# A change to a kernel

A Trainium2 kernel in Tile for eight cores. Each change is traced through the code before it is run; then its result is given, and at the end why.

## The inputs

From the reference program:

~~~python
kernel_name = 'mk_xattn_ffn_d1_seqx_r4_d8befa'
~~~

The reference program's inputs, by name, type and shape, before any split over the cores:

~~~text
x: bfloat16 [8, 256, 512]
ctx_2048: bfloat16 [8, 256, 512]
L0_xattn_time_decay: bfloat16 [512]
L0_xattn_time_first: bfloat16 [512]
L0_ffn_gate_w: bfloat16 [8, 512]
L0_ffn_w1: bfloat16 [8, 512, 2048]
L0_ffn_b1: bfloat16 [8, 2048]
L0_ffn_w2: bfloat16 [8, 2048, 512]
L0_ffn_b2: bfloat16 [8, 512]
~~~

## The kernel

This version passes the check below.

~~~python
import concourse.bass as bass
import concourse.tile as tile
from concourse import mybir
from concourse.masks import make_identity
from concourse.libnrt import get_dma_mask_from_physical, logical_to_physical_core_id, PhysicalAddress
F32 = mybir.dt.float32
BF16 = mybir.dt.bfloat16
F16 = mybir.dt.float16
U32 = mybir.dt.uint32
ACT = mybir.ActivationFunctionType
ALU = mybir.AluOpType
AX = mybir.AxisListType
EPS = 1e-5
UMAX = 75.0
SHIFT = 38.0
PRE = 4
W1_CHUNKS = [[(4, 4), (8, 4), (12, 4)]] * 2
TINY = 1e-12
N_ENG = 8
PIECES = [(0, 0, 256), (1, 256, 256), (0, 256, 256), (1, 0, 128), (1, 128, 128)]
AREAS = [(0, 0, 256, (0,)), (1, 256, 256, (1,)), (0, 256, 256, (2,)), (1, 0, 256, (3, 4))]
def input_shard_spec():
    m = ("core_a", "core_b", "hbm")
    return {"x": (m, None, None), "ctx_2048": (m, None, None)}
def _engines(mask, n):
    bits = [e for e in range(16) if mask >> e & 1][:n]
    assert len(bits) == n
    return sum(1 << e for e in bits)
class Pinned:
    def __init__(self, tc, eng):
        self.tc, self.eng = tc, eng
    def __getattr__(self, name):
        f = getattr(self.eng, name)
        return lambda *a, **k: self.tc.keep_in_program_order(f(*a, **k))
def kernel(tc, ins, outs):
    nc = tc.nc
    x, ctx = ins["x"], ins["ctx_2048"]
    td, tf = ins["L0_xattn_time_decay"], ins["L0_xattn_time_first"]
    gw, w1, b1 = ins["L0_ffn_gate_w"], ins["L0_ffn_w1"], ins["L0_ffn_b1"]
    w2, b2 = ins["L0_ffn_w2"], ins["L0_ffn_b2"]
    out = outs[0]
    with tc.sbuf_pool(name="sb", bufs=1) as sb, tc.sbuf_pool(name="wk", bufs=2) as wk:
        every = sb.tile([1, 8, 8], F32, name="every")
        gat = [sb.tile([128, 8, n], BF16, name=f"gat{i}") for i, (_, _, n, _) in enumerate(AREAS)]
        with tc.collective(
            replica_groups=[list(range(8))],
            shared_outs=[every[:], *[t[:] for t in gat]],
            sems=8,
        ) as cc:
            body(tc, nc, cc, sb, wk, every, gat, x, ctx, td, tf, gw, w1, b1, w2, b2, out)
def body(tc, nc, cc, sb, wk, every, gat, x, ctx, td, tf, gw, w1, b1, w2, b2, out):
    P = 128
    xt = sb.tile([P, 2, 512], BF16, name="xt")
    vt = sb.tile([P, 2, 512], BF16, name="vt")
    tdu = sb.tile([8, P], BF16, name="tdu")
    gwt = sb.tile([8, 512], BF16, name="gwt")
    b1t = sb.tile([P, P], BF16, name="b1t")
    pre = [sb.tile([P, 8, 4, 2 * P], BF16, name=f"pre{i}", tag=f"pre{i}") for i in range(2)]
    xv = x[0].rearrange("(p a) c -> p a c", p=P)
    nc.sync.dma_start(out=xt[:, 0], in_=xv[:, 0])
    nc.scalar.dma_start(out=xt[:, 1], in_=xv[:, 1])
    nc.scalar.preload_act_table_set("natural_log_exp_and_others")
    nc.sync.dma_start(out=tdu[0:4, :], in_=td.rearrange("(g p) -> g p", p=P))
    nc.scalar.dma_start(out=tdu[4:8, :], in_=tf.rearrange("(g p) -> g p", p=P))
    nc.sync.dma_start(out=vt[:], in_=ctx[0].rearrange("(p a) c -> p a c", p=P))
    def load_pre(i, e0, n):
        return nc.sync.dma_start(
            out=pre[i][:, e0 : e0 + n],
            in_=w1[e0 : e0 + n, :, i * 2 * P : (i + 1) * 2 * P].rearrange("e (kc p) f -> p e kc f", p=P),
        )
    for e in range(0, 8, 2):
        load_pre(0, e, 2)
        if e == 0:
            nc.sync.dma_start(out=gwt[:], in_=gw[:, :])
        if e == 2:
            nc.sync.dma_start(out=b1t[:], in_=b1.rearrange("e (f p) -> (e f) p", p=P))
    for e, n in ((0, 2), (2, 2), (4, 1)):
        load_pre(1, e, n)
    V, S, G_, T = (Pinned(tc, e) for e in (nc.vector, nc.scalar, nc.gpsimd, nc.tensor))
    idb = sb.tile([P, P], BF16, name="idb")
    make_identity(nc, idb[:])
    b2r = sb.tile([P, 2, 512], BF16, name="b2r")
    G_.memset(b2r[:], 0.0)
    idh = sb.tile([P, P], F16, name="idh")
    V.tensor_copy(idh[:], idb[:])
    eps = sb.tile([P, 1], F32, name="eps")
    V.memset(eps[:], EPS)
    ones = sb.tile([P, P], BF16, name="ones")
    V.memset(ones[:], 1.0)
    h_tok = sb.tile([P, 2, 512], F32, name="h_tok")
    hnT = sb.tile([P, 4, 256], BF16, name="hnT")
    L = sb.tile([P, 2, 8], F32, name="L")
    b1T = sb.tile([P, P], F32, name="b1T")
    sel = sb.tile([1, 8], U32, name="sel")
    with tc.psum_pool(name="ps1", bufs=1) as ps1:
        AB = sb.tile([P, 4, 2, 130], BF16, name="AB")
        G_.memset(AB[:, :, 1, 0:1], TINY)
        st = sb.tile([P, 3, 6], F32, name="st")
        mv = sb.tile([P, 2, 2], F32, name="mv")
        rstd = sb.tile([P, 2], F32, name="rstd")
        xn = sb.tile([P, 2, 512], F16, name="xn")
        xT = [ps1.tile([P, 2, 256], BF16, name=f"xT{i}", tag=t) for i, t in enumerate(("xT", "hL"))]
        vT = [ps1.tile([P, 2, 256], BF16, name=f"vT{i}", tag=t) for i, t in enumerate(("vT", "hK1"))]
        xS = sb.tile([P, 4, 256], BF16, name="xS")
        vS = sb.tile([P, 4, 256], BF16, name="vS")
        tdT = ps1.tile([P, 8], BF16, name="tdT", tag="kT1")
        def early(n, tag, src):
            e = ps1.tile([P, 256], F32, name="early", tag=tag)
            for _ in range(n):
                T.matmul(e[:, 0 : src.shape[-1]], idb[:], src, start=True, stop=True)
        early(6, "m1", idb[:])
        for a in range(2):
            for g in range(4):
                T.transpose(xT[g // 2][:, g % 2, a * P : (a + 1) * P], xt[:, a, g * P : (g + 1) * P], idb[:])
        T.transpose(tdT[:], tdu[:], idb[0:8, 0:8])
        early(3, "m1", xt[:, 0, 0:256])
        def v_in(i):
            for g in range(2):
                for a in range(2):
                    c = (2 * i + g) * P
                    T.transpose(vT[i][:, g, a * P : (a + 1) * P], vt[:, a, c : c + P], idb[:])
        def norm(a, g):
            c = slice(g * 256, g * 256 + 256)
            V.tensor_scalar(
                xn[:, a, c], xt[:, a, c], mv[:, a, 0:1], rstd[:, a : a + 1], ALU.subtract, ALU.mult
            )
        kT = [ps1.tile([P, 256], F16, name=f"kT{g}", tag=f"kT{g}")[:] for g in range(2)]
        k23 = ps1.tile([P, 2, 256], F16, name="k23", tag="hK0")
        kT.extend((k23[:, 0], k23[:, 1]))
        def k_in(g, a):
            T.transpose(kT[g][:, a * P : (a + 1) * P], xn[:, a, g * P : (g + 1) * P], idh[:])
        par = sb.tile([P, 4], F32, name="par")
        eu = sb.tile([P, 4], F32, name="eu")
        ed = sb.tile([P, 4], F32, name="ed")
        dec = sb.tile([P, 4], F32, name="dec")
        dec2 = sb.tile([P, 4], F32, name="dec2")
        def moments(a, c):
            V.bn_aggr(mv[:, a], st[:, c])
            S.activation(rstd[:, a : a + 1], mv[:, a, 1:2], ACT.Ln, bias=eps[:])
        def rsqrt(a):
            S.activation(rstd[:, a : a + 1], rstd[:, a : a + 1], ACT.Exp, scale=-0.5)
        V.bn_stats(st[:, 0], xt[:, 0])
        V.bn_stats(st[:, 1], xt[:, 1, 0:P])
        moments(0, slice(0, 1))
        rsqrt(0)
        V.bn_stats(st[:, 2], xt[:, 1, P:512])
        V.tensor_scalar(par[:], tdT[:, 4:8], -UMAX, UMAX, ALU.max, ALU.min)
        S.activation(ed[:], tdT[:, 0:4], ACT.Exp)
        moments(1, slice(1, 3))
        S.activation(dec[:], ed[:], ACT.Exp, scale=-1.0)
        rsqrt(1)
        S.activation(eu[:], par[:], ACT.Exp)
        v_in(0)
        norm(0, 0)
        k_in(0, 0)
        k_in(1, 0)
        norm(0, 1)
        norm(1, 0)
        k_in(2, 0)
        k_in(3, 0)
        k_in(0, 1)
        k_in(1, 1)
        v_in(1)
        nmr = sb.tile([P, 1], F32, name="nmr")
        V.scalar_tensor_tensor(nmr[:], mv[:, 1, 0:1], -1.0, rstd[:, 1:2], ALU.mult, ALU.mult)
        V.tensor_copy(xS[:, 2:4], xT[1][:])
        ru = sb.tile([P, 4], F32, name="ru")
        D = sb.tile([P, 4, P], BF16, name="D")
        DD = sb.tile([P, 4, P], BF16, name="DD")
        def diag(m, w, g, n):
            G_.affine_select(
                out=m[:, g : g + n], in_=w[:, g : g + n].unsqueeze(2).to_broadcast([P, n, P]),
                compare_op=ALU.is_equal, fill=0.0, base=0, pattern=[[0, n], [-1, P]], channel_multiplier=1,
            )
        diag(DD, dec, 0, 2)
        G_.tensor_scalar(ru[:], par[:], 0.0, None, ALU.max)
        diag(D, eu, 0, 2)
        diag(DD, dec, 2, 2)
        G_.tensor_tensor(dec2[:], dec[:], dec[:], ALU.mult)
        diag(D, eu, 2, 2)
        S.copy(xS[:, 0:2], xT[0][:])
        S.activation(
            xn[:, 1, 256:512], xt[:, 1, 256:512], ACT.Identity, bias=nmr[:], scale=rstd[:, 1:2]
        )
        S.copy(vS[:, 0:2], vT[0][:])
        yT = sb.tile([P, 4, 256], BF16, name="yT")
        gT = sb.tile([P, 4, 17], BF16, name="gT")
        G_.memset(gT[:, :, 16:17], 1.0)
        st2 = sb.tile([P, 2, 6], F32, name="st2")
        M = sb.tile([P, 4], F32, name="M")
        bia = sb.tile([P, 4], F32, name="bia")
        F1 = sb.tile([P, 4, 256], BF16, name="F1")
        t1 = sb.tile([P, 4, 256], BF16, name="t1")
        r = sb.tile([P, 4, 256], BF16, name="r")
        lden = sb.tile([P, 4, 256], F32, name="lden", tag="lden")
        def k_max(g):
            V.reduce_max(M[:, g : g + 1], kT[g], axis=AX.X, negate=True)
        def k_bias(g, n=1):
            V.scalar_tensor_tensor(
                bia[:, g : g + n], M[:, g : g + n], SHIFT, ru[:, g : g + n], ALU.add, ALU.subtract
            )
        def k_exp(g):
            S.activation(F1[:, g], kT[g], ACT.Exp, bias=bia[:, g : g + 1])
            if g > 0:
                G_.tensor_tensor(t1[:, g], F1[:, g], vS[:, g], ALU.mult)
        cP = {}
        cT = {(0, 1): "kT0", (1, 1): "kT1", (0, 0): "vT", (1, 0): "kT0", (2, 1): "kT1", (3, 1): "hK0", (2, 0): "kT0", (3, 0): "kT1"}
        def pair(g, i, src):
            cP[g, i] = ps1.tile([P, P], F32, name=f"cP{g}{i}", tag=cT[g, i])
            T.matmul(cP[g, i][:], DD[:, g], src[:, g, 0:P], start=True, stop=False)
            T.matmul(cP[g, i][:], idb[:], src[:, g, P : 2 * P], start=False, stop=True)
        def scan(g, i):
            V.tensor_tensor_scan(
                AB[:, g, i, 1 : P + 1], dec2[:, g : g + 1].to_broadcast([P, P]), cP[g, i][:], 0.0, ALU.mult, ALU.add
            )
        def ahead(dst, g, src):
            T.matmul(dst[:], D[:, g], src[:, g], start=True, stop=False)
            T.matmul(dst[:, P : 2 * P], idb[:], src[:, g, 0:P], start=False, stop=False)
        def rest(dst, g, i):
            T.matmul(dst[:, 0:P], idb[:], AB[:, g, i, 0:P], start=False, stop=False)
            T.matmul(dst[:, P : 2 * P], DD[:, g], AB[:, g, i, 0:P], start=False, stop=True)
        dn, nm = [None] * 4, [None] * 4
        def den0(g):
            dn[g] = ps1.tile([P, 256], F32, name=f"den{g}", tag=("hL", "hK1", "vT", "hK1")[g])
            ahead(dn[g], g, F1)
        def den1(g):
            rest(dn[g], g, 1)
            S.activation(lden[:, g], dn[g][:], ACT.Ln)
        def inv(g):
            S.activation(r[:, g], lden[:, g], ACT.Exp, scale=-1.0)
        def num0(g):
            nm[g] = ps1.tile([P, 256], F32, name=f"num{g}", tag=("m1", "hL", "hK0", "kT0")[g])
            ahead(nm[g], g, t1)
        def num1(g):
            rest(nm[g], g, 0)
        def y(g):
            V.tensor_tensor(yT[:, g], nm[g][:], r[:, g], ALU.mult)
        hK, hX = [], []
        def logit(src, g, first=False, last=False, halves=(0, 1)):
            for a in halves:
                T.matmul(
                    ST[:, a], src[:, g, a * P : (a + 1) * P], gT[:, g],
                    start=(first and a == 0), stop=(last and a == 1),
                )
        def h_add(g, halves=(0, 1)):
            for a in halves:
                T.matmul(
                    (hK, hX)[g // 2][a][:, g % 2 * P : (g % 2 + 1) * P],
                    yT[:, g, a * P : (a + 1) * P], idb[:], start=False, stop=(g % 2 == 1),
                )
        def x_part(i, a, tag):
            h = ps1.tile([P, 256], F32, name=f"h{i}{a}", tag=tag)
            T.matmul(h[:], idb[:], xt[:, a, i * 256 : (i + 1) * 256], start=True, stop=False)
            return h
        k_in(2, 1)
        k_in(3, 1)
        gP = ps1.tile([P, 4, 8], BF16, name="gP", tag="m1")
        for g in range(4):
            T.transpose(gP[:, g], gwt[:, g * P : (g + 1) * P], idb[0:8, 0:8])
        early(2, "hL", xt[:, 0, 0:256])
        gTb = sb.tile([P, 4, 8], BF16, name="gTb")
        k_max(0)
        k_max(1)
        k_bias(0)
        k_bias(1)
        V.reduce_max(M[:, 2:4], k23[:], axis=AX.X, negate=True)
        k_exp(0)
        k_exp(1)
        S.copy(gTb[:], gP[:])
        pair(0, 1, F1)
        V.tensor_tensor(t1[:, 0], F1[:, 0], vS[:, 0], ALU.mult)
        k_bias(2, 2)
        scan(0, 1)
        S.copy(vS[:, 2:4], vT[1][:])
        G_.tensor_scalar(AB[:, :, 0, 0:1], vS[:, :, 0:1], TINY, None, ALU.mult)
        gm = ps1.tile([P, 8], F32, name="gm", tag="m1")
        gmS = sb.tile([P, 1, 8], F32, name="gmS")
        k_exp(2)
        den0(0)
        pair(1, 1, F1)
        scan(1, 1)
        pair(0, 0, t1)
        scan(0, 0)
        for g in range(4):
            T.matmul(gm[:], ones[:], gTb[:, g], start=(g == 0), stop=(g == 3))
        S.mul(gmS[:, 0], gm[:], 1.0 / 512)
        hK.append(x_part(0, 0, "xT"))
        k_exp(3)
        g32 = sb.tile([P, 4, 8], F32, name="g32")
        den1(0)
        den0(1)
        pair(1, 0, t1)
        scan(1, 0)
        den1(1)
        pair(2, 1, F1)
        scan(2, 1)
        num0(0)
        num1(0)
        pair(3, 1, F1)
        scan(3, 1)
        den0(2)
        inv(0)
        inv(1)
        pair(2, 0, t1)
        scan(2, 0)
        y(0)
        den1(2)
        den0(3)
        den1(3)
        inv(2)
        inv(3)
        pair(3, 0, t1)
        scan(3, 0)
        num0(1)
        num1(1)
        y(1)
        G_.tensor_tensor(g32[:], gTb[:], gmS[:].to_broadcast([P, 4, 8]), ALU.subtract)
        G_.tensor_copy(gT[:, :, 0:8], g32[:])
        G_.tensor_tensor(gT[:, :, 8:16], g32[:], gT[:, :, 0:8], ALU.subtract)
        num0(2)
        num1(2)
        num0(3)
        num1(3)
        hK.append(x_part(0, 1, "m1"))
        h_add(0)
        h_add(1)
        hX.append(x_part(1, 0, "kT1"))
        n3 = nm[3]
        y(2)
        ST = ps1.tile([P, 2, 17], F32, name="ST", tag="hL")
        h_add(2, (0,))
        hX.append(x_part(1, 1, "vT"))
        for a in (0, 1):
            c = slice(a * P, (a + 1) * P)
            V.tensor_tensor(yT[:, 3, c], n3[:, c], r[:, 3, c], ALU.mult)
            h_add(3, (a,))
            if a == 0:
                h_add(2, (1,))
        hq = sb.tile([P, 2], F32, name="hq")
        junk = sb.tile([P, 2, 256], BF16, name="junk")
        def square(c):
            S.activation(
                junk[:, c], (hK, hX)[c][1][:], ACT.Square, scale=512**-0.5, accum_out=hq[:, c : c + 1]
            )
        square(0)
        V.bn_stats(st2[:, 0], hK[0][:])
        square(1)
        for g in range(4):
            logit(xS, g, first=(g == 0))
            logit(yT, g, last=(g == 3))
        V.bn_stats(st2[:, 1], hX[0][:])
        warm = ps1.tile([P, 256], F32, name="warm", tag="hK1")
        b1P = ps1.tile([P, P], BF16, name="b1P", tag="kT0")
        for i in range(7):
            T.matmul(warm[:], idb[:], xt[:, 0, 0:256], start=True, stop=True)
            if i == 4:
                T.transpose(b1P[:], b1t[:], idb[:])
        mv2 = sb.tile([P, 3], F32, name="mv2")
        rs2 = sb.tile([P, 2], F32, name="rs2")
        stS = sb.tile([P, 2, 17], F32, name="stS")
        ns = sb.tile([P, 1], F32, name="ns")
        S.activation(ns[:], ST[:, 1, 16:17], ACT.Square, scale=1.0 / 512)
        S.copy(stS[:], ST[:])
        S.mul(mv2[:, 0:1], ST[:, 1, 16:17], 1.0 / 512)
        Lr = sb.tile([P, 2, 8], F32, name="Lr")
        G_.tensor_tensor(Lr[:], stS[:, :, 0:8], stS[:, :, 8:16], ALU.add)
        qe = sb.tile([P, 1], F32, name="qe")
        V.bn_aggr(mv2[:, 1:3], st2[:])
        V.scalar_tensor_tensor(qe[:], hq[:, 0:1], EPS, hq[:, 1:2], ALU.add, ALU.add)
        S.activation(rs2[:, 1:2], mv2[:, 2:3], ACT.Ln, bias=eps[:])
        S.activation(rs2[:, 0:1], ns[:], ACT.Ln, scale=-1.0, bias=qe[:])
        sent = S.activation(rs2[:], rs2[:], ACT.Exp, scale=-0.5)
        S.copy(b1T[:], b1P[:])
        ls = ps1.tile([1, 8], F32, name="ls", tag="hK0")
        for a in range(2):
            T.matmul(ls[:], rs2[:, 1 - a : 2 - a], Lr[:, a], start=(a == 0), stop=(a == 1))
        for a in range(2):
            G_.tensor_scalar(L[:, a], Lr[:, a], rs2[:, 1 - a : 2 - a], None, ALU.mult)
        hn = sb.tile([P, 2, 512], BF16, name="hn")
        def hn_part(c, o, n):
            V.tensor_scalar(
                hn[:, 0, c * 256 + o : c * 256 + n], (hK, hX)[c][0][:, o:n], mv2[:, 1:2], rs2[:, 1:2],
                ALU.subtract, ALU.mult,
            )
        nmr2 = sb.tile([P, 2], F32, name="nmr2")
        V.scalar_tensor_tensor(nmr2[:], mv2[:, 0:2], -1.0, rs2[:], ALU.mult, ALU.mult)
        mine = sb.tile([1, 8], F32, name="mine")
        hn_part(0, 0, 64)
        V.tensor_copy(mine[:], ls[:])
        tc.add_manual_dep(
            load_pre(1, 5, 3).ins, sent.ins.name,
            mybir.DependencyInfo(mybir.DependencyClass.Sync, mybir.DependencyReason.DATA),
            reason="the logits go first",
        )
        for c in range(2):
            hn_part(c, 64 - 64 * c, (256, P)[c])
            S.activation(
                hn[:, 1, c * 256 : (c + 1) * 256], (hK, hX)[c][1][:], ACT.Identity, bias=nmr2[:, 0:1], scale=rs2[:, 0:1]
            )
        S.activation(hn[:, 0, 384:512], hX[0][:, P : 2 * P], ACT.Identity, bias=nmr2[:, 1:2], scale=rs2[:, 1:2])
        inc = cc.remote_dma_broadcast_einops(
            every[:], mine[:], remote_sem=cc.sems[0], repeat="R p f -> S p R f", local_sem=cc.sems[6]
        )
        cc.wait_inc(
            cc.sems[6], nc.gpsimd.remote_dma_broadcast_local_sem_inc,
            acquire_for_writing=[mine[:]], block_collective=True,
        )
        cc.wait_inc(cc.sems[0], inc, acquire=[every[:]])
        hnP = [ps1.tile([P, 2, 256], BF16, name=f"hnP{i}", tag=t) for i, t in enumerate(("hL", "hK0"))]
        def touch(i, e, n=96):
            T.matmul(warm[:, 0:n], idb[:], pre[i][:, e, 0, 0:n], start=True, stop=True)
        for e in range(0, 8, 2):
            touch(0, e)
        for i in range(2):
            for a in (1, 0):
                for g in range(2):
                    c = (2 * i + g) * P
                    T.transpose(hnP[i][:, g, a * P : (a + 1) * P], hn[:, a, c : c + P], idb[:])
        for e in range(0, 3, 2):
            touch(1, e, 128)
        for g in range(2):
            S.copy(hnT[:, g], hnP[0][:, g])
        S.preload_act_table_set("gelu_apprx_tanh_and_others")
        tot = sb.tile([1, 8], F32, name="tot")
        V.reduce_sum(tot[:], every[:].rearrange("p s e -> p e s"), axis=AX.X)
        top = sb.tile([1, 8], F32, name="top")
        V.max(top[:], tot[:])
        V.max_index(sel[:], top[:], tot[:])
        V.tensor_copy(hnT[:, 2:4], hnP[1][:])
        w1s = [
            [sb.tile([P, 4, n * P], BF16, name=f"w1s{k}{c}") for c, (_, n) in enumerate(W1_CHUNKS[k])]
            for k in range(2)
        ]
        w2s = [sb.tile([P, 16, 512], BF16, name=f"w2s{k}") for k in range(2)]
        es, ep, ev = [], [], []
        def load_w1(k, c):
            f0, n = W1_CHUNKS[k][c]
            nc.sync.dma_start(
                out=w1s[k][c][:],
                in_=w1[bass.ds(es[k], 1), :, f0 * P : (f0 + n) * P].rearrange(
                    "o (kc p) f -> p (o kc) f", p=P
                ),
            )
        def load_w2(k, c):
            nc.sync.dma_start(
                out=w2s[k][:, c * 4 : (c + 1) * 4],
                in_=w2[bass.ds(es[k], 1), c * 512 : (c + 1) * 512, :].rearrange(
                    "o (f p) d -> p (o f) d", p=P
                ),
            )
        def experts(engine):
            _, v = nc.values_load_multi_w_load_instructions(
                sel[0:1, 0:2], engines=[engine], min_val=0, max_val=7,
                skip_runtime_bounds_check_because="max_index over 8 values is below 8",
            )
            return v
        es.extend(experts(mybir.EngineType.SP))
        for c in range(2):
            load_w1(0, c)
        for k in range(2):
            nc.sync.dma_start(out=b2r[0:P:32, k], in_=b2[bass.ds(es[k], 1), :].to_broadcast([4, 512]))
        load_w1(0, 2)
        for c in range(len(W1_CHUNKS[1])):
            load_w1(1, c)
        b2s = sb.tile([P, 2, 512], BF16, name="b2s")
        for c in range(4):
            load_w2(0, c)
        for c in range(4):
            load_w2(1, c)
        ev.extend(experts(mybir.EngineType.DVE))
        b1sel = sb.tile([P, 2, 16], F32, name="b1sel")
        for k in range(2):
            nc.vector.tensor_copy(b1sel[:, k], b1T[:, bass.ds(ev[k] * 16, 16)])
        dl = sb.tile([P, 2, 1], F32, name="dl")
        nc.vector.tensor_copy(dl[:], L[:, :, bass.ds(ev[0], 1)])
        nc.vector.tensor_tensor(dl[:], dl[:], L[:, :, bass.ds(ev[1], 1)], ALU.subtract)
        rw = sb.tile([P, 2, 2], F32, name="rw")
        G = [sb.tile([P, 16, 256], BF16, name=f"G{k}") for k in range(2)]
        SA = [sb.tile([P, 4, 4, 2, P], BF16, name=f"SA{k}") for k in range(2)]
        SB = [sb.tile([P, 4, 4, 2, 256], BF16, name=f"SB{k}", tag=f"pre{k}") for k in range(2)]
        acc = h_tok
        blocks = []
        tags = ("m1", "xT", "vT", "kT1", "hL", "kT0", "hK0", "hK1")
        def mm1(k, ft):
            n = len(blocks)
            ps = ps1.tile([P, 256], F32, name="hps", tag=tags[4 + n % 4 if n < 12 else (n - 12) % 8])
            blocks.append((k, ft))
            for kc in range(4):
                if ft < PRE:
                    w = pre[ft // 2][:, bass.ds(ep[k], 1), kc, ft % 2 * P : (ft % 2 + 1) * P].rearrange(
                        "p o f -> p (o f)"
                    )
                else:
                    c = max(i for i, (f0, _) in enumerate(W1_CHUNKS[k]) if f0 <= ft)
                    f = ft - W1_CHUNKS[k][c][0]
                    w = w1s[k][c][:, kc, f * P : (f + 1) * P]
                T.matmul(ps[:], w, hnT[:, kc], start=(kc == 0), stop=(kc == 3))
            nc.scalar.activation(
                G[k][:, ft], ps[:], ACT.Gelu_apprx_tanh, bias=b1sel[:, k, ft : ft + 1]
            )
        def A(k, a, i):
            return G[k].rearrange("p (c i j) t -> p c i j t", i=2, j=2)[:, :, i, :, a * P : (a + 1) * P]
        def B(k, i, c):
            return w2s[k].rearrange("p (c i j) d -> p c i j d", i=2, j=2)[:, :, i, :, c * 256 : (c + 1) * 256]
        def sa(k, i, eng, c=slice(0, 4)):
            x, y, op = (
                (A(k, 1, 0), A(k, 1, 1), ALU.add),
                (SA[k][:, 0], A(k, 0, 0), ALU.subtract),
                (A(k, 0, 0), A(k, 1, 0), ALU.subtract),
                (A(k, 0, 1), SA[k][:, 1], ALU.subtract),
            )[i - 1]
            eng.tensor_tensor(SA[k][:, i - 1, c], x[:, c], y[:, c], op)
        W = [w2s[k].rearrange("p (c i j) (h d) -> p c i h j d", i=2, j=2, h=2) for k in range(2)]
        def sums_b(k, c, steps=(0, 1, 2)):
            if 0 in steps:
                V.tensor_tensor(SB[k][:, 0:2, c], W[k][:, c, :, 1], W[k][:, c, 0], ALU.subtract)
            if 1 in steps:
                V.tensor_tensor(SB[k][:, 2, c], W[k][:, c, 1, 1], SB[k][:, 0, c], ALU.subtract)
            if 2 in steps:
                V.tensor_tensor(SB[k][:, 3, c], W[k][:, c, 1, 0], SB[k][:, 2, c], ALU.subtract)
        banks = {}
        free = list(tags[4:] + tags[:4])
        def pr(k, i):
            if (k, i) not in banks:
                free.append(free.pop(0))
                banks[k, i] = ps1.tile([P, 256], F32, name=f"pr{k}{i}", tag=free[-1])
            return banks[k, i]
        def prod(k, i, cs=range(4), cols=slice(0, 256), dst=None):
            dst = pr(k, i) if dst is None else dst
            l, r = {
                1: (A(k, 0, 0), B(k, 0, 0)),
                2: (A(k, 0, 1), B(k, 1, 0)),
                5: (SA[k][:, 0], SB[k][:, 0]),
                6: (SA[k][:, 1], SB[k][:, 2]),
                7: (SA[k][:, 2], SB[k][:, 1]),
                3: (SA[k][:, 3], B(k, 1, 1)),
                4: (A(k, 1, 1), SB[k][:, 3]),
            }[i]
            for c in cs:
                for f in range(2):
                    T.matmul(
                        dst[:], l[:, c, f], r[:, c, f, cols], start=(c == 0 and f == 0), stop=(c == 3 and f == 1)
                    )
        def part(a, c0, n=256):
            return acc[:, a, c0 : c0 + n]
        def add(k, src, a, c0, o=None):
            dst = part(a, c0, src.shape[-1])
            V.scalar_tensor_tensor(dst if o is None else o, src, rw[:, k, a : a + 1], dst, ALU.mult, ALU.add)
        def far(src, scale=None):
            t = wk.tile([P, 256], F32, name="far", tag="far", bufs=4)
            if scale is None:
                S.copy(t[:], src)
            else:
                S.activation(t[:], src, ACT.Copy, scale=scale)
            return t[:]
        def add_far(k, src, a, c0):
            G_.tensor_tensor(part(a, c0), part(a, c0), far(src, rw[:, k, a : a + 1]), ALU.add)
        p1 = [sb.tile([P, 256], F32, name=f"p1{k}") for k in range(2)]
        u2 = [sb.tile([P, 256], F32, name=f"u2{k}") for k in range(2)]
        u3 = [sb.tile([P, 256], F32, name=f"u3{k}") for k in range(2)]
        ov = out.rearrange("r (p a) c -> a p r c", a=2)
        o_area = [sb.tile([P, n], BF16, name=f"o{j}") for j, (_, _, n, _) in enumerate(AREAS)]
        def final(i, src):
            a, c0, n = PIECES[i]
            j = next(j for j, q in enumerate(AREAS) if i in q[3])
            a0, d0 = AREAS[j][1:3]
            o = o_area[j][:, c0 - a0 : c0 - a0 + n]
            add(1, src, a, c0, o)
            for arm in tc.SwitchCoreId([mybir.EngineType.Pool, mybir.EngineType.SP, mybir.EngineType.Activation]):
                rank = arm.logical % 8
                if rank == 0:
                    if i != AREAS[j][3][-1]:
                        continue
                    for q in AREAS[j][3]:
                        cc.wait_inc(cc.sems[1 + q], 7 * N_ENG, acquire=[gat[j][:]])
                    nc.scalar.dma_start(out=ov[a, :, 0, a0 : a0 + d0], in_=o_area[j][:])
                    nc.sync.dma_start(out=ov[a, :, 1:8, a0 : a0 + d0], in_=gat[j][:, 1:8])
                else:
                    me = int(arm) % 128
                    to = logical_to_physical_core_id(arm.logical - rank, arm.node_id_4, trn_type="TRN2")
                    pa = PhysicalAddress.from_phys(to, node_id=arm.node_id_4)
                    cc.remote_dma(
                        gat[j][:, rank, c0 - a0 : c0 - a0 + n],
                        o,
                        remote_sem=cc.sems[1 + i],
                        local_sem=cc.sems[7],
                        pid=pa.pnc,
                        routing_id=pa.rid,
                        dma_engine_mask=_engines(get_dma_mask_from_physical(me, to), N_ENG),
                    )
                    cc.wait_inc(cc.sems[7], N_ENG, acquire_for_writing=[o], block_collective=i == len(PIECES) - 1)
        ep.extend(experts(mybir.EngineType.PE))
        for i in range(2):
            for k in range(2):
                for ft in range(2 * i, 2 * i + 2):
                    mm1(k, ft)
                    if len(blocks) == 1:
                        touch(1, 4, 2)
        TH = sb.tile([P, 4, 2, P], BF16, name="TH")
        SW = sb.tile([P, 4, 2, 256], BF16, name="SW")
        cm = sb.tile([P, 4, 256], F32, name="cm", tag="lden")
        q1 = sb.tile([P, 256], F32, name="q1")
        v2, v3, v4 = (sb.tile([P, 256], F32, name=f"v{i}") for i in (2, 3, 4))
        hb = [[hnT[:, 2 * k : 2 * k + 2, j * P : (j + 1) * P] for j in range(2)] for k in range(2)]
        wa = [[w1s[0][0][:, 2 * k : 2 * k + 2, i * 256 : (i + 1) * 256] for k in range(2)] for i in range(2)]
        for i, x, y in ((0, hb[0][1], hb[0][0]), (2, hb[1][1], hb[0][1]), (1, hb[1][1], TH[:, 0]), (3, hb[1][0], TH[:, 1])):
            V.tensor_tensor(TH[:, i], x, y, ALU.subtract)
        for c in range(2):
            for a in range(2):
                V.tensor_copy(h_tok[:, a, c * 256 : (c + 1) * 256], (hK, hX)[c][a][:])
        for i, x, y, op in (
            (0, wa[1][0], wa[1][1], ALU.add),
            (1, SW[:, 0], wa[0][0], ALU.subtract),
            (2, wa[0][0], wa[1][0], ALU.subtract),
            (3, wa[0][1], SW[:, 1], ALU.subtract),
        ):
            V.tensor_tensor(SW[:, i], x, y, op)
        px = {}
        def xprod(i):
            l, r = {
                1: (wa[0][0], hb[0][0]),
                2: (wa[0][1], hb[1][0]),
                5: (SW[:, 0], TH[:, 0]),
                6: (SW[:, 1], TH[:, 1]),
                7: (SW[:, 2], TH[:, 2]),
                3: (SW[:, 3], hb[1][1]),
                4: (wa[1][1], TH[:, 3]),
            }[i]
            p = ps1.tile([P, 256], F32, name=f"px{i}", tag=tags[len(px) % 4])
            px[i] = p[:]
            for f in range(2):
                for kc in range(2):
                    c = slice(f * P, (f + 1) * P)
                    T.matmul(p[:, c], l[:, kc, c], r[:, kc], start=(kc == 0), stop=(kc == 1))
        def xsum(i, j, x, y):
            fb = "p (f t) -> p f t"
            V.tensor_tensor(
                cm[:, 2 * i : 2 * i + 2, j * P : (j + 1) * P], x.rearrange(fb, f=2), y[:].rearrange(fb, f=2), ALU.add
            )
        nc.scalar.activation(rw[:, 0, :], dl[:, :, 0], ACT.Tanh, scale=0.5)
        nc.scalar.activation(rw[:, 1, :], dl[:, :, 0], ACT.Tanh, scale=-0.5)
        V.tensor_scalar(rw[:], rw[:], 0.5, 0.5, ALU.mult, ALU.add)
        def late_gelu(f):
            nc.scalar.activation(G[0][:, 4 + f], cm[:, f], ACT.Gelu_apprx_tanh, bias=b1sel[:, 0, 4 + f : 5 + f])
        xprod(1)
        S.copy(q1[:], px[1])
        xprod(2)
        xsum(0, 0, px[2], q1)
        xprod(6)
        V.tensor_tensor(v2[:], px[6], q1[:], ALU.add)
        xprod(7)
        V.tensor_tensor(v3[:], px[7], v2[:], ALU.add)
        V.stream_shuffle(
            b2s.rearrange("p k c -> p (k c)").bitcast(U32), b2r.rearrange("p k c -> p (k c)").bitcast(U32), [0] * 32
        )
        mm1(0, 8)
        xprod(5)
        V.tensor_tensor(v4[:], px[5], v2[:], ALU.add)
        xsum(1, 1, px[5], v3)
        xprod(3)
        xsum(0, 1, px[3], v4)
        mm1(0, 9)
        xprod(4)
        xsum(1, 0, px[4], v3)
        for ft in range(10, 16):
            mm1(0, ft)
            if ft < 14:
                late_gelu(ft - 10)
        db2 = sb.tile([P, 512], BF16, name="db2")
        V.tensor_tensor(db2[:], b2s[:, 0], b2s[:, 1], ALU.subtract)
        for i in (1, 3, 2, 4):
            sa(0, i, G_, 0)
        G_.tensor_tensor(acc[:], acc[:], b2s[:, 1:2].to_broadcast([P, 2, 512]), ALU.add)
        for i in (1, 3, 2, 4):
            sa(0, i, G_, 2)
        for a in range(2):
            V.scalar_tensor_tensor(acc[:, a], db2[:], rw[:, 0, a : a + 1], acc[:, a], ALU.mult, ALU.add)
        for c in (1, 3):
            for i in (1, 3, 2, 4):
                sa(0, i, V, c)
        for i in (1, 3, 2, 4):
            sa(1, i, G_, 0)
        for ft in range(PRE, 16):
            mm1(1, ft)
            if ft % 4 == 3:
                for i in (1, 3, 2, 4):
                    sa(1, i, V if ft < 8 else G_, ft // 4)
                if ft == 7:
                    sums_b(0, 0, (0, 1))
        for c in range(1, 4):
            sums_b(0, c, (0,))
            sums_b(0, c - 1, (2,))
            sums_b(0, c, (1,))
        prod(0, 1, range(3))
        prod(0, 2, range(3))
        prod(0, 1, (3,))
        prod(0, 2, (3,))
        S.copy(p1[0][:], pr(0, 1)[:])
        add_far(0, pr(0, 1)[:], 0, 0)
        add_far(0, pr(0, 2)[:], 0, 0)
        sums_b(1, 0, (0,))
        sums_b(0, 3, (2,))
        sums_b(1, 0, (1,))
        prod(0, 5)
        add_far(0, pr(0, 5)[:], 0, 256)
        add_far(0, pr(0, 5)[:], 1, 256)
        prod(0, 6)
        V.tensor_tensor(u2[0][:], pr(0, 6)[:], p1[0][:], ALU.add)
        prod(0, 7)
        add_far(0, u2[0][:], 0, 256)
        sums_b(1, 1, (0,))
        sums_b(1, 0, (2,))
        sums_b(1, 1, (1,))
        V.tensor_tensor(u3[0][:], pr(0, 7)[:], u2[0][:], ALU.add)
        prod(0, 3)
        add_far(0, pr(0, 3)[:], 0, 256)
        prod(1, 1, range(3))
        prod(1, 2, range(3))
        sums_b(1, 2, (0,))
        sums_b(1, 1, (2,))
        sums_b(1, 2, (1,))
        prod(1, 1, (3,))
        prod(1, 2, (3,))
        S.copy(p1[1][:], pr(1, 1)[:])
        add_far(0, u3[0][:], 1, 256)
        add_far(0, u3[0][:], 1, 0)
        sums_b(1, 3, (0,))
        sums_b(1, 2, (2,))
        sums_b(1, 3, (1,))
        add(1, pr(1, 1)[:], 0, 0)
        final(0, pr(1, 2)[:])
        prod(1, 5)
        add(1, pr(1, 5)[:], 1, 256)
        add_far(1, pr(1, 5)[:], 0, 256)
        prod(1, 6)
        V.tensor_tensor(u2[1][:], pr(1, 6)[:], p1[1][:], ALU.add)
        add_far(1, u2[1][:], 1, 0)
        prod(1, 7)
        add(1, u2[1][:], 1, 256)
        final(1, pr(1, 7)[:])
        sums_b(1, 3, (2,))
        add(1, u2[1][:], 0, 256)
        prod(1, 3)
        final(2, pr(1, 3)[:])
        add(1, pr(1, 7)[:], 1, 0)
        prod(0, 4)
        add(0, pr(0, 4)[:], 1, 0)
        for i in range(2):
            free.append(free.pop(0))
            last = ps1.tile([P, P], F32, name=f"last{i}", tag=free[-1])
            prod(1, 4, cols=slice(i * P, (i + 1) * P), dst=last)
            final(3 + i, last[:])
~~~

## The check

Each version is built for the chip and then run in the instruction-level simulator with its race detector on. The run must end, and the outputs must be finite and agree with the reference within bounds. A version can fail by a data race, a semaphore race, a deadlock, NaN or inf, wrong values, a read of memory that it has not written, or a refusal by the build. The simulator fills memory that was never written with NaN and refuses most reads of bytes that still belong to an earlier tile. Tile gives a tile its slot at its first write; tiles of one tag take their slots in the order in which the code first writes them, while other ready work may be reordered; a deadlock over slots is found when the kernel is built.

## Change 1, to the kernel above

~~~diff
--- before.py
+++ after.py
@@ -83,8 +83,11 @@
     G_.memset(b2r[:], 0.0)
     idh = sb.tile([P, P], F16, name="idh")
     V.tensor_copy(idh[:], idb[:])
-    eps = sb.tile([P, 1], F32, name="eps")
-    V.memset(eps[:], EPS)
+    st = sb.tile([P, 24], F32, name="st")
+    st2 = sb.tile([P, 15], F32, name="st2")
+    for t, i in ((st, 6), (st, 21), (st2, 12)):
+        V.memset(t[:, i : i + 2], 0.0)
+        V.memset(t[:, i + 2 : i + 3], 512 * EPS)
     ones = sb.tile([P, P], BF16, name="ones")
     V.memset(ones[:], 1.0)
     h_tok = sb.tile([P, 2, 512], F32, name="h_tok")
@@ -95,7 +98,6 @@
     with tc.psum_pool(name="ps1", bufs=1) as ps1:
         AB = sb.tile([P, 4, 2, 130], BF16, name="AB")
         G_.memset(AB[:, :, 1, 0:1], TINY)
-        st = sb.tile([P, 3, 6], F32, name="st")
         mv = sb.tile([P, 2, 2], F32, name="mv")
         rstd = sb.tile([P, 2], F32, name="rstd")
         xn = sb.tile([P, 2, 512], F16, name="xn")
@@ -136,17 +138,17 @@
         dec2 = sb.tile([P, 4], F32, name="dec2")
         def moments(a, c):
             V.bn_aggr(mv[:, a], st[:, c])
-            S.activation(rstd[:, a : a + 1], mv[:, a, 1:2], ACT.Ln, bias=eps[:])
+            S.activation(rstd[:, a : a + 1], mv[:, a, 1:2], ACT.Ln)
         def rsqrt(a):
             S.activation(rstd[:, a : a + 1], rstd[:, a : a + 1], ACT.Exp, scale=-0.5)
-        V.bn_stats(st[:, 0], xt[:, 0])
-        V.bn_stats(st[:, 1], xt[:, 1, 0:P])
-        moments(0, slice(0, 1))
+        V.bn_stats(st[:, 0:6], xt[:, 0])
+        V.bn_stats(st[:, 9:15], xt[:, 1, 0:P])
+        moments(0, slice(0, 9))
         rsqrt(0)
-        V.bn_stats(st[:, 2], xt[:, 1, P:512])
+        V.bn_stats(st[:, 15:21], xt[:, 1, P:512])
         V.tensor_scalar(par[:], tdT[:, 4:8], -UMAX, UMAX, ALU.max, ALU.min)
         S.activation(ed[:], tdT[:, 0:4], ACT.Exp)
-        moments(1, slice(1, 3))
+        moments(1, slice(9, 24))
         S.activation(dec[:], ed[:], ACT.Exp, scale=-1.0)
         rsqrt(1)
         S.activation(eu[:], par[:], ACT.Exp)
@@ -186,7 +188,6 @@
         yT = sb.tile([P, 4, 256], BF16, name="yT")
         gT = sb.tile([P, 4, 17], BF16, name="gT")
         G_.memset(gT[:, :, 16:17], 1.0)
-        st2 = sb.tile([P, 2, 6], F32, name="st2")
         M = sb.tile([P, 4], F32, name="M")
         bia = sb.tile([P, 4], F32, name="bia")
         F1 = sb.tile([P, 4, 256], BF16, name="F1")
@@ -343,12 +344,12 @@
                 junk[:, c], (hK, hX)[c][1][:], ACT.Square, scale=512**-0.5, accum_out=hq[:, c : c + 1]
             )
         square(0)
-        V.bn_stats(st2[:, 0], hK[0][:])
+        V.bn_stats(st2[:, 0:6], hK[0][:])
         square(1)
         for g in range(4):
             logit(xS, g, first=(g == 0))
             logit(yT, g, last=(g == 3))
-        V.bn_stats(st2[:, 1], hX[0][:])
+        V.bn_stats(st2[:, 6:12], hX[0][:])
         warm = ps1.tile([P, 256], F32, name="warm", tag="hK1")
         b1P = ps1.tile([P, P], BF16, name="b1P", tag="kT0")
         for i in range(7):
@@ -367,7 +368,7 @@
         qe = sb.tile([P, 1], F32, name="qe")
         V.bn_aggr(mv2[:, 1:3], st2[:])
         V.scalar_tensor_tensor(qe[:], hq[:, 0:1], EPS, hq[:, 1:2], ALU.add, ALU.add)
-        S.activation(rs2[:, 1:2], mv2[:, 2:3], ACT.Ln, bias=eps[:])
+        S.activation(rs2[:, 1:2], mv2[:, 2:3], ACT.Ln)
         S.activation(rs2[:, 0:1], ns[:], ACT.Ln, scale=-1.0, bias=qe[:])
         sent = S.activation(rs2[:], rs2[:], ACT.Exp, scale=-0.5)
         S.copy(b1T[:], b1P[:])
~~~

### Trace

1. The diff, hunk by hunk.
 - Hunk 1 removes tile `eps` and its memset. It allocates `st` as `[P, 24]` and `st2` as `[P, 15]`, both F32 in pool `sb`, and writes columns 6..8 and 21..23 of `st` and 12..14 of `st2` with six Vector memsets.
 - Hunk 2 removes the old `st` of `[P, 3, 6]`.
 - Hunk 3 drops `bias=eps[:]` from the Ln in `moments`, moves the three `bn_stats` outputs to columns 0:6, 9:15 and 15:21, and gives the aggregates the ranges 0:9 and 9:24.
 - Hunk 4 removes the old `st2` of `[P, 2, 6]`.
 - Hunk 5 moves the two later `bn_stats` outputs to 0:6 and 6:12 of `st2`.
 - Hunk 6 drops the bias from the Ln that writes `rs2[:, 1:2]`.
 No PSUM bank, semaphore, pool tag with an explicit name or DMA is touched.

2. Names. Is `eps` still read anywhere? Its readers were `moments` and the `rs2[:, 1:2]` Ln, and both lose it. The Ln that writes `rs2[:, 0:1]` uses `bias=qe[:]`, and `qe` takes the Python constant `EPS`. `st` and `st2` are made earlier than all their uses, in the same function and in pool `sb`, so no name is read undefined. The loop variables `t` and `i` are rebound by later loops or shadowed inside comprehensions and functions; no later line reads these leftovers.

3. Written bytes, with the loop run by hand.
 - Trip 1, `(st, 6)`: columns 6 and 7 get 0.0, column 8 gets 512·1e-5 = 0.00512.
 - Trip 2, `(st, 21)`: columns 21 and 22 get 0.0, column 23 gets 0.00512.
 - Trip 3, `(st2, 12)`: columns 12 and 13 get 0.0, column 14 gets 0.00512.
 The statistics fill `st` 0..5, 9..14 and 15..20, and `st2` 0..5 and 6..11. All 24 and all 15 columns have exactly one writer. The aggregate over 0:9 reads 0..5 and 6..8; the one over 9:24 reads 9..20 and 21..23; the one over `st2[:]` reads 0..14. Nothing unwritten is read, and no write falls on another's columns.

4. Order. All memsets, `bn_stats` and `bn_aggr` are on Vector, where `V` keeps program order. Does the memset land before an aggregate reads it? The Trainium skill warns in its VectorE page that back-to-back Vector instructions do not by themselves make a read after a write safe; a semaphore is wanted. Here the tiles come from a Tile pool and the access goes through tracked tile views, so the dependency is recorded and the wait is generated. The `bn_stats` into 15:21 is issued after `moments(0, slice(0, 9))` read 0..8: disjoint columns. The Ln on Scalar reads `mv[:, a, 1:2]` after the tracked Vector write, as that line did before. No wait disappears except the one on `eps`, whose producer is gone too.

5. Does a three-element group mean what the change needs? A `bn_stats` output has six fields, and the passing code aggregates one such block or two. The new groups have three fields, so each block must be two halves of three: count, mean and count times variance, for even and odd elements. The Trainium skill does not say how these fields are laid out. Under that reading the ranges hold 9/3 = 3, 15/3 = 5 and 15/3 = 5 groups, all whole numbers.

6. Values under that reading. For row 0: counts 256 + 256 + 0 = 512. The mean is unchanged, since the added group has weight 0. The sum of squares grows by 0.00512, and 0.00512/512 = 1e-5 = `EPS`. For row 1: `bn_stats` sees 128 and then 384 columns, so the counts are 64 + 64 + 192 + 192 + 0 = 512, giving the same 1e-5. For `st2`: `hK[0]` and `hX[0]` are 256 columns each, so 128·4 + 0 = 512, again 1e-5. The Ln then receives var + EPS, exactly what the bias supplied before.

7. Could a zero count divide by zero? A merge divides by the joint count. The empty group comes last in each range, so any running count is already 512 when it is merged; a pooled sum divides by 512 as well. Only an implementation that divides each group's third field by its own count would give infinity or NaN here, and the printed lines do not show one. That remains a residual doubt rather than a finding.

8. Who else reads the changed variance? `mv[:, a, 1:2]` feeds only the Ln; `norm` and `nmr` read column 0 and `rstd`. `mv2[:, 2:3]` feeds only the Ln; `nmr2` reads `mv2[:, 0:2]`, which are means, and `hn_part` reads `mv2[:, 1:2]`. No use receives EPS twice. For the a = 1 half after the residual, `rs2[:, 0:1]` goes through `qe`, which still adds EPS once through `hq[:, 0:1]`, so both halves have the same epsilon.

9. Legality. `bn_aggr` now takes a flat `[P, 9]` or `[P, 15]` input in place of `[P, n, 6]`. The bytes are contiguous fp32 in SBUF, aligned to 4, and the output `[P, 2]` is as before. A builder check for a multiple of six would refuse 9 and 15; no printed line shows one, and the three-field layout makes three the natural unit. The memsets are fp32 to SBUF, legal on Vector. An Ln without a bias has the same form as `S.activation(ed[:], tdT[:, 0:4], ACT.Exp)`, and the Ln stays in the preloaded set. The `bn_stats` outputs remain `[P, 6]`.

10. Space and slots. `st` goes from 72 to 96 bytes a partition, `st2` from 48 to 60, and `eps` goes away; growth is negligible. Pool `sb` has `bufs=1`, and `st` and `st2` are each allocated once and share no tag with another tile, so neither waits for a slot.

11. Weighing. The riskiest new access is `V.bn_aggr(mv[:, a], st[:, c])` over nine columns with a group of count zero. It is closed by the writes of columns 0..8 and by the arithmetic 0.00512/512 = EPS over a total count of 512. What stays open is only whether the aggregate takes a number of groups that is odd and one of weight zero. The forecast is that the kernel passes with the same numbers up to rounding.

Verdict before the run: it passes the check (chance of passing: 82 in 100).

### Result

The version passed the check.

## Why change 1 passed

A near version produced NaN or inf:

~~~text
concourse.bass_interp.WorkerFailure: Worker process crashed during simulation: 1 (exit code 1), 2 (exit code 1), 3 (exit code 1), 4 (exit code 1), 5 (exit code 1), 6 (exit code 1), 7 (exit code 1), 8 (exit code 1)
Worker 1 raised bass_rust.NonfiniteError: mv_157 has 128 nan elements, 100%
(The other workers' errors are in this exception's `raised`, and on stderr.)
~~~

From that version to this one:

~~~diff
--- before.py
+++ after.py
@@ -84,7 +84,7 @@
     idh = sb.tile([P, P], F16, name="idh")
     V.tensor_copy(idh[:], idb[:])
-    st = sb.tile([P, 21], F32, name="st")
+    st = sb.tile([P, 24], F32, name="st")
     st2 = sb.tile([P, 15], F32, name="st2")
-    for t, i in ((st, 6), (st2, 12)):
+    for t, i in ((st, 6), (st, 21), (st2, 12)):
         V.memset(t[:, i : i + 2], 0.0)
         V.memset(t[:, i + 2 : i + 3], 512 * EPS)
@@ -149,5 +149,5 @@
         V.tensor_scalar(par[:], tdT[:, 4:8], -UMAX, UMAX, ALU.max, ALU.min)
         S.activation(ed[:], tdT[:, 0:4], ACT.Exp)
-        moments(1, slice(6, 21))
+        moments(1, slice(9, 24))
         S.activation(dec[:], ed[:], ACT.Exp, scale=-1.0)
         rsqrt(1)
~~~

The fragile place is the group of count zero that carries EPS. `moments(0, slice(0, 9))` and `V.bn_aggr(mv2[:, 1:3], st2[:])` put it last, so the total count is already 512 when it is merged. It adds 0.00512 to the summed squares, and 0.00512 / 512 = 1e-5.

For row 1 the lines that keep this are the second memset entry `(st, 21)` and `moments(1, slice(9, 24))`: counts 64, 64, 192, 192, then 0.

The near version had `st` as `[P, 21]`, no group at 21, and `moments(1, slice(6, 21))`. It shared row 0's group, so row 1's aggregate began with count 0. Its message, `mv_157 has 128 nan elements, 100%`, names `mv`. Row 0's range and the aggregate into `mv2` are the same in both versions, so the fault is in row 1's aggregate. Its columns 6..20 were all written in the near version too, so the NaN is not unwritten memory; what differs is that the group of count zero comes first. 128 elements fit a one-column view such as `mv[:, a, 1:2]`, though the message names no instruction.

The likely mechanism is a running merge that divides by the joint count, giving 0/0 at a first group of count zero. The deciding rule, that the empty group must not come first, comes from the message and the code. The chip's aggregate was not run.

The trace in hindsight. The forecast was right. Step 7 decided it with "The empty group comes last in each range, so any running count is already 512", and step 6's counts recompute.

Step 7's "Only an implementation that divides each group's third field by its own count would give infinity or NaN here" speaks of this version, with the empty group last, and the result does not contradict it. It is not a general test of danger: the near version gave NaN with such a group first, under the same simulator that passes with it last.

The result settles for the simulator and builder the doubts of steps 5, 9 and 11: three-field groups, lengths 9 and 15, and an odd number of groups with one of weight zero.

To carry over. When a constant is folded into a statistics merge as a group of count zero, check for every aggregate range that a group with a nonzero count stands before it, above all when two ranges could share the group.
